# A change to a kernel

A Trainium2 kernel in raw Bass. Each change is traced through the code before it is run; then its result is given, and at the end why.

## The inputs

From the reference program:

~~~python
kernel_name = 'mk_xattn_ffn_d2_seqx_r4_db55a1'
~~~

The reference program's inputs, by name, type and shape:

~~~text
x: float32 [4, 1024, 256]
ctx_1024: float32 [4, 77, 256]
L0_xattn_Wg: float32 [256, 256]
L0_xattn_bg: float32 [256]
L0_xattn_Wo: float32 [256, 256]
L0_xattn_bo: float32 [256]
L0_ffn_W: float32 [8, 256, 256]
L0_ffn_b: float32 [8, 256]
L0_ffn_logits: float32 [8]
L0_ffn_u: float32 [8]
L1_xattn_Wq: float32 [256, 1024]
L1_xattn_Wk: float32 [256, 1024]
L1_xattn_Wv: float32 [256, 1024]
L1_xattn_Wo: float32 [1024, 256]
L1_ffn_w_gate: float32 [1024, 256]
L1_ffn_w_up: float32 [1024, 256]
L1_ffn_w_down: float32 [256, 1024]
~~~

## The kernel

This version passes the check below. Parts that the changes do not touch are left out, as marked.

~~~python
from contextlib import ExitStack
import concourse.bass as bass
from concourse import mybir
F32 = mybir.dt.float32
F32R = mybir.dt.float32r
BF16 = mybir.dt.bfloat16
F16 = mybir.dt.float16
U32 = mybir.dt.uint32
ALU = mybir.AluOpType
ACT = mybir.ActivationFunctionType
AX = mybir.AxisListType.X
P = 128
B, S, D = 4, 1024, 256
DC = D // P
NB = B * S // P
BPB = S // P
KEYS = 77
H, HD = 16, 64
HK = H * KEYS
NCH = -(-HK // P)
PAIRS = H // 2
BANK = 512
HEAD_GROUPS = ((0, 6), (6, 12), (12, 16))
T_GROUPS = ((0, 4), (4, 8), (8, 10))
OPS = 8
INNER = 1024
IC = INNER // P
EPS = 1e-5
MASKED = -3.0e38
MAGIC = 1.5 * 2.0 ** 23
OFFSET_16 = 1536.0
MAGIC_16 = 2.0 ** 23 + (0x6400 + OFFSET_16 - 1024)
QMAX = 127.0
CLIP = 1e-5
PADV = P - 1
def wait(eng, sem, count):
    if not (isinstance(count, int) and count <= 0):
        eng.wait_ge(sem, count)
def overlaps(j):
    return [p for p in range(PAIRS) if 2 * KEYS * p < P * (j + 1) and 2 * KEYS * (p + 1) > P * j]
def build(nc, x, cT_in, a_wg, a_bg, a_wo, a_bo, f_w, f_b, f_logits, f_u,
          b_wqT, b_wk, b_wv, b_wo, w_gateT, w_upT, w_downT, out):
    ctx = ExitStack()
    with ctx:
        def sem(name):
            return ctx.enter_context(nc.semaphore(name))
        def alloc(stack, name, shape, dt=F32):
            return stack.enter_context(nc.sbuf_tensor(name, shape, dt))
# ... lines 49 to 70 left out
        b_all = alloc(ctx, "b_all", [P, NB])
        abs_sum = alloc(ctx, "abs_sum", [P, 4])
        w_sum = alloc(ctx, "w_sum", [P, 4])
        w_mean = alloc(ctx, "w_mean", [P, 4])
        w_inv = alloc(ctx, "w_inv", [P, 4])
        with ExitStack() as ffn:
            wq_b = {n: alloc(ffn, f"wq_{n}", [P, 2 * INNER], BF16) for n in ("g", "u", "d")}
            raw = {n: alloc(ffn, f"raw_{n}", [P, 2 * INNER]) for n in ("g", "u", "d")}
            wtmp = alloc(ffn, "wtmp", [P, 2 * INNER])
            wtmp_b = alloc(ffn, "wtmp_b", [P, 2 * INNER], BF16)
        FFN_BYTES = 3 * 2 * INNER * 2 + 3 * 2 * INNER * 4 + 2 * INNER * 6
        assert FFN_BYTES <= (B - 1) * 2 * DC * HK * 4
        ab = ExitStack()
        with ExitStack() as early:
            wk_hi = alloc(early, "wk_hi", [P, DC, H * HD], F32R)
            wv_hi = alloc(early, "wv_hi", [P, DC, H * HD], F32R)
        m_all = alloc(ab, "m_all", [P, B, 2, DC, HK], F32R)
        m_hi, m_lo = m_all[:, :, 0], m_all[:, :, 1]
# ... lines 89 to 91 left out
        before = ExitStack()
# ... lines 93 to 182 left out
        bank = [ctx.enter_context(nc.psum_tensor(f"bank{i}", [P, BANK], F32)) for i in range(8)]
        split_hi, split_lo, ld_c, ld_a, ld_pick, ld_k, ld_q, ld_v, ld_wo, ld_sel, ld_ffn = (
            sem(n) for n in ("split_hi", "split_lo", "ld_c", "ld_a", "ld_pick", "ld_k", "ld_q", "ld_v", "ld_wo", "ld_sel", "ld_ffn"))
        st_out = [sem("st_even"), sem("st_odd")]
        ld_x = [sem(f"ld_x{b}") for b in range(B)]
        consts, dve_seq, picked_ok, pick_ln, pick_z = (sem(n) for n in ("consts", "dve_seq", "picked_ok", "pick_ln", "pick_z"))
        nz_ok, cnt_ok, mask_ok, k_gate, cwo_ok = (sem(n) for n in ("nz_ok", "cnt_ok", "mask_ok", "k_gate", "cwo_ok"))
        prep_mm, prep_hi, prep_lo, sel_hi = (sem(n) for n in ("prep_mm", "prep_hi", "prep_lo", "sel_hi"))
        phase = sem("phase")
        a_stats, a_mv, a_eps, a_rstd, a_xn, a_T, a_Thi, a_Tlo, a_sc, a_nmax, a_exp, a_eT, a_eThi, a_eTlo, a_rden, a_pv = (
            sem("a_" + n) for n in ("stats", "mv", "eps", "rstd", "xn", "T", "Thi", "Tlo", "sc", "nmax", "exp", "eT",
                                    "eThi", "eTlo", "rden", "pv"))
        a_shift, f_shift = sem("a_shift"), sem("f_shift")
        f_x1, f_stats, f_mv, f_eps, f_rstd, f_xn, f_bias, f_T, f_Thi, f_Tlo, f_mm, f_x2 = (
            sem("f_" + n) for n in ("x1", "stats", "mv", "eps", "rstd", "xn", "bias", "T", "Thi", "Tlo", "mm", "x2"))
        b_stats, b_mv, b_eps, b_rstd, b_xn, b_T, b_Thi, b_Tlo, b_pv, b_x3 = (
            sem("b_" + n) for n in ("stats", "mv", "eps", "rstd", "xn", "T", "Thi", "Tlo", "pv", "x3"))
# ... lines 200 to 202 left out
        b_sc, b_nmax, b_exp = sem("b_sc"), sem("b_nmax"), sem("b_exp")
        b_pT, b_pThi, b_pTlo = sem("b_pT"), sem("b_pThi"), sem("b_pTlo")
        e_pad, v_zero, v_pair, vw_mm, vw_hi, vw_lo = (sem(n) for n in ("e_pad", "v_zero", "v_pair", "vw_mm", "vw_hi", "vw_lo"))
        w_abs, w_summed, w_ready = sem("w_abs"), sem("w_summed"), sem("w_ready")
        c_scales, c_qt, c_T, c_qT, c_hmax, c_c2, c_r2, c_sy, c_sh, c_hqf, c_hT, c_hqT, c_dn, c_y = (
            sem("c_" + n) for n in ("scales", "qt", "T", "qT", "hmax", "c2", "r2", "sy", "sh", "hqf",
                                    "hT", "hqT", "dn", "y"))
        c_silu, c_h = sem("c_silu"), sem("c_h")
        c_gu = sem("c_gu")
        UNROLL = 4
        def pipeline(eng, step, depth, lead=0, first=0, last=NB):
            start = first + depth + 2
            count = (last - lead - start) // UNROLL * UNROLL
            for t in range(first - lead, start):
                step(t, t % 2, lambda k, t=t: first <= t - k < last)
            with eng.Fori(0, count // UNROLL) as i:
                for j in range(UNROLL):
                    step(i * UNROLL + start + j, (start + j) % 2, lambda k: True)
            for t in range(start + count, last + depth):
                step(t, t % 2, lambda k, t=t: first <= t - k < last)
        def stage_b(eng, step, at_batch, batches=range(1, B)):
            def steps(t):
                for j in range(UNROLL):
                    step(t + j, (j + 1) % 2, lambda k: True)
            for t in range(7):
                if t == 3 and 0 in batches:
                    at_batch(0)
                step(t, t % 2, lambda k, t=t: t >= k)
            with eng.Fori(0, 4 // UNROLL) as i:
                steps(i * UNROLL + 7)
            with eng.Fori(0, B - 2) as b:
                at_batch(b + 1)
                with eng.Fori(0, BPB // UNROLL) as i:
                    steps(b * BPB + i * UNROLL + BPB + 3)
            if B - 1 in batches:
                at_batch(B - 1)
            for t in range((B - 1) * BPB + 3, NB + 5):
                step(t, t % 2, lambda k, t=t: t - k < NB)
        def slot4(t, k):
            return slots4[(id4[0] - k) % 4]
        slots4, id4 = [0, 1, 2, 3], [0]
        def pipeline4(eng, step, depth, last=NB):
            start = -(-depth // 4) * 4
            for t in range(start):
                id4[0] = t % 4
                step(t, t % 2, lambda k, t=t: 0 <= t - k < last)
            with eng.Fori(0, (last - start) // 4) as n:
                t = n * 4 + start
                for i in range(4):
                    id4[0] = i
                    step(t + i, i % 2, lambda k: True)
            for t in range(last, last + depth):
                id4[0] = t % 4
                step(t, t % 2, lambda k, t=t: 0 <= t - k < last)
        def wait_apart(eng, *needs):
            counts = [(sem_, n if isinstance(n, int) else eng.compute_val(n)) for sem_, n in needs]
            eng.wait_ge(consts, 4)
            for sem_, n in counts:
                wait(eng, sem_, n)
        FIRST_VALUES = {-1: range(0, 2), 0: range(2, 4), 1: range(4, 6), 2: range(6, 8), 3: range(8, NCH)}
        T_SUM = (B - 1) * BPB + 8
        def batch_of(g):
            return g // BPB
        def block(tile, g):
            return tile[:, bass.ds(g, 1), :].rearrange("p o d -> p (o d)")
        N_GATE, N_CWO, N_K, N_V, N_M = DC, B, PAIRS, PAIRS, DC * H
        FIRST_CWO = N_GATE
        FIRST_K = FIRST_CWO + N_CWO
        FIRST_V = FIRST_K + N_K
        FIRST_M = FIRST_V + N_V
        N_PREP = FIRST_M + N_M
        def low_parts(n):
            return min(n, FIRST_V) + min(max(n - FIRST_M, 0), N_M)
        HALF_W, HALF_P = H * HD // 2, PAIRS // 2
        SPLITS = [(cT_hi[:, :, :], cT_lo[:, :, :], cT[:, :, :], ld_c)]
# ... lines 278 to 282 left out
        OF_K, OF_V, OF_Q = 1, 3, 5
        PREP_BANKS = 7
        blk = ctx.enter_context(nc.Block())
        @blk.sync
        def _(sp):
            sp.dma_start(cT[:, :, :], cT_in.rearrange("(c p) n -> p c n", p=P)).then_inc(ld_c, 16)
            sp.dma_start(wg0[:, :, :], a_wg.rearrange("(c p) n -> p c n", p=P)).then_inc(ld_a, 16)
            with nc.allow_non_contiguous_dma(reason="256 biases, once"):
                sp.dma_start(bg[:, :], a_bg.rearrange("(c p) -> p c", p=P)).then_inc(ld_a, 16)
            sp.dma_start(wo0[:, :, :], a_wo.rearrange("(c p) n -> p c n", p=P)).then_inc(ld_a, 16)
            sp.dma_start(bo[:, :], a_bo.rearrange("(o n) -> o n", o=1).broadcast_to([KEYS, D])).then_inc(ld_a, 16)
            sp.dma_start(logit[:, :], f_logits.rearrange("(o n) -> o n", o=1)).then_inc(ld_pick, 16)
            sp.dma_start(uni[:, :], f_u.rearrange("(o n) -> o n", o=1)).then_inc(ld_pick, 16)
            sp.dma_start(wk[:, :, :], b_wk.rearrange("(c p) n -> p c n", p=P)).then_inc(ld_k, 16)
            sp.dma_start(wv[:, :, :], b_wv.rearrange("(c p) n -> p c n", p=P)).then_inc(ld_v, 16)
            sp.dma_start(wqT[:, :, :], b_wqT.rearrange("(c p) n -> p c n", p=P)).then_inc(ld_q, 16)
            xb = x.rearrange("b (g p) d -> b p g d", p=P)
            sp.dma_start(xs[:, 0:BPB, :], xb[0]).then_inc(ld_x[0], 16)
            sp.dma_start(wo1[:, :, :], b_wo.rearrange("(c p) n -> p c n", p=P)).then_inc(ld_wo, 16)
            sp.wait_ge(picked_ok, 1)
            op = sp.value_load(picked[0:1, 0:1], min_val=0, max_val=OPS - 1)
            sp.dma_start(wsel[:, :, :], f_w[bass.ds(op, 1), :, :].rearrange("o (c p) n -> p (o c) n", p=P)).then_inc(ld_sel, 16)
            sp.dma_start(bsel[:, :], f_b[bass.ds(op, 1), :].broadcast_to([P, D])).then_inc(ld_sel, 16)
            sp.wait_ge(prep_mm, N_PREP)
            for b in range(1, B):
                sp.dma_start(xs[:, b * BPB:(b + 1) * BPB, :], xb[b]).then_inc(ld_x[b], 16)
            sp.wait_ge(b_sc, 3 * (B - 1) * BPB)
            for n, src in (("g", w_gateT), ("u", w_upT), ("d", w_downT)):
                sp.dma_start(raw[n][:, :].rearrange("p (c n) -> p c n", n=src.shape[1]),
                             src.rearrange("(c p) n -> p c n", p=P)).then_inc(ld_ffn, 16)
            outb = out.rearrange("b (g p) d -> (b g) p d", p=P)
            with sp.Fori(0, NB // 2) as i:
                for q in range(2):
                    sp.wait_ge(c_y, i * 2 + q + 1)
                    sp.dma_start(outb[bass.ds(i * 2 + q, 1), :, :].rearrange("o p d -> (o p) d"), y[:, q, :]).then_inc(st_out[q], 16)
            for q in range(2):
                sp.wait_ge(st_out[q], 16 * (NB // 2))
        @blk.gpsimd
        def _(pool):
            gp = nc.gpsimd
            gp.memset(ident[:, :], 0.0).then_inc(consts, 1)
            gp.memset(mhalf[:, :], -0.5).then_inc(consts, 1)
            gp.memset(ones[:, :], 1.0).then_inc(consts, 1)
            gp.memset(ones_b[:, :], 1.0).then_inc(consts, 1)
# ... lines 327 to 331 left out
            def inverse_root(ready, mv, ve, rs, eps_done, done, free, g, par):
                wait_apart(pool, (ready, g + 1), *([(free, g - 1)] if free else []))
                gp.tensor_scalar(ve[:, par, :], mv[:, par, 1:2], EPS, 1.0, ALU.add, ALU.mult).then_inc(eps_done, 1)
                pool.wait_ge(eps_done, g + 1)
                gp.tensor_tensor(rs[:, par, :], ve[:, par, :], mhalf[:, :], ALU.pow).then_inc(done, 1)
            def norm_shift(mv, rs, sh, rstd_done, free, done, g, par):
                wait_apart(pool, (rstd_done, g + 1), (free, g - 1))
                gp.tensor_scalar(sh[:, par, :], mv[:, par, 0:1], rs[:, par, :], -1.0, ALU.mult, ALU.mult).then_inc(done, 1)
            pool.wait_ge(prep_mm, FIRST_M)
            gp.memset(pair_vT[:, :, :], 0.0).then_inc(v_zero, 1)
            def step_a(t, par, live):
                if live(7):
                    g = t - 7
                    pool.wait_ge(f_xn, g + 1)
                    if isinstance(g, int) and g == 0:
                        pool.wait_ge(ld_sel, 32)
                    gp.tensor_tensor(block(xs, g), block(xs, g), bsel[:, :], ALU.add).then_inc(f_bias, 1)
                if live(5):
                    inverse_root(f_mv, meanvar2, var_eps2, rstd2, f_eps, f_rstd, f_xn, t - 5, (par + 1) % 2)
                    norm_shift(meanvar2, rstd2, shift2, f_rstd, f_xn, f_shift, t - 5, (par + 1) % 2)
                if live(-1):
                    inverse_root(a_mv, meanvar, var_eps, rstd, a_eps, a_rstd, a_xn, t + 1, (par + 1) % 2)
                    norm_shift(meanvar, rstd, shift, a_rstd, a_xn, a_shift, t + 1, (par + 1) % 2)
            pipeline(pool, step_a, 9, lead=1)
            pool.drain().then_inc(phase, 1)
            pool.wait_ge(phase, 4)
            gp.memset(e[:, :, HK:NCH * P], 0.0).then_inc(e_pad, 1)
            pool.wait_ge(e_pad, 1)
            def pair_values(b):
                for half in range(2):
                    rows = slice(half * HD, (half + 1) * HD)
                    at = PADV + half * KEYS
                    gp.tensor_copy(pair_vT[rows, :, at:at + KEYS],
                                   vT[rows, :, bass.ds(b, 1), :].rearrange("p c o k -> p c (o k)")).then_inc(v_pair, 1)
                    wait_apart(pool, (v_pair, 2 * b + half + 1))
            def step_b(t, par, live):
                if live(4):
                    inverse_root(n_mv, meanvar3, var_eps3, rstd3, n_eps, n_rstd, None, t - 4, par)
                    norm_shift(meanvar3, rstd3, shift3, n_rstd, n_ab, n_shift, t - 4, par)
                if live(0):
                    inverse_root(b_mv, meanvar, var_eps, rstd, b_eps, b_rstd, None, t, par)
                if live(2):
                    g, q = t - 2, par
                    for i, (h0, h1) in enumerate(HEAD_GROUPS):
                        pool.wait_ge(b_rden, 3 * g + i + 1)
                        eh = e[:, q, h0 * KEYS:h1 * KEYS].rearrange("p (h k) -> p h k", k=KEYS)
                        gp.tensor_tensor(eh, eh, rden[:, q, h0:h1].rearrange("p (h o) -> p h o", o=1).broadcast_to(
                            [P, h1 - h0, KEYS]), ALU.mult).then_inc(b_norm, 1)
                if isinstance(t, int) and t == T_SUM:
                    pool.wait_ge(w_abs, 1)
                    gp.partition_all_reduce(w_sum[:, :], abs_sum[:, :], P, bass.bass_isa.ReduceOp.add).then_inc(w_summed, 1)
            stage_b(pool, step_b, lambda b: (pool.wait_ge(vw_mm, NCH * (b + 1)), pair_values(b + 1)), batches=range(B - 1))
            pool.drain().then_inc(phase, 1)
            def step_c(t, par, live):
                if live(3):
                    g, q = t - 3, (par + 1) % 2
                    up = s_up[:, slot4(t, 3), :]
                    wait_apart(pool, (c_r2, g + 1), (c_hqf, g - 1))
                    gp.tensor_scalar(s_h[:, q, 0:1], r2[:, q, :], up, QMAX, ALU.mult, ALU.mult).then_inc(c_sh, 1)
                    wait_apart(pool, (c_sh, g + 1), (c_hT, g - 1))
                    gp.tensor_scalar(hq_f[:, q, :], h[:, q, :], s_h[:, q, 0:1], MAGIC_16, ALU.mult, ALU.add).then_inc(c_hqf, 1)
            pipeline4(pool, step_c, 6)
        @blk.tensor
        def _(pe):
            mm = nc.tensor.matmul
            def split_mm(o, a_hi, a_lo, c_hi, c_lo, start, stop):
                mm(o, a_hi, c_hi, start=start, stop=False)
                mm(o, a_hi, c_lo, start=False, stop=False)
                return mm(o, a_lo, c_hi, start=False, stop=stop)
# ... lines 401 to 448 left out
            def value_out(b, chunks=range(NCH), banks=(4, 5, 6)):
                pe.wait_ge(v_pair, 2 * b + 2)
                for j in chunks:
                    if j < 3:
                        wait(pe, b_pTlo, 3 * BPB * b)
                        wait(pe, b_pThi, 3 * BPB * b)
                    else:
                        pe.wait_ge(vw_hi, NCH * b + j - 2)
                        pe.wait_ge(vw_lo, NCH * b + j - 2)
                    ps = overlaps(j)
                    for p in ps:
                        at = P * j - 2 * KEYS * p + PADV
                        last = mm(bank[banks[j % 3]][:, 0:D], pair_vT[:, p, at:at + P], wo1[:, p, :],
                                  start=p == ps[0], stop=p == ps[-1])
                    last.then_inc(vw_mm, 1)
                if NCH - 1 in chunks:
                    wait_apart(pe, (vw_hi, NCH * (b + 1)), (vw_lo, NCH * (b + 1)))
# ... lines 466 to 469 left out
            COPIES = 3
            def step_a(t, par, live):
# ... lines 472 to 500 left out
                if live(2):
# ... lines 502 to 505 left out
                    for c in range(DC):
                        gates = [gt[:, bass.ds(b, 1), c, :].broadcast_to([P, COPIES, KEYS + 1]) for gt in (gate_hi, gate_lo)]
                        last = split_mm(SC[:, 0:COPIES * (KEYS + 1)], xT_hi[:, q, c, :], xT_lo[:, q, c, :],
                                        gates[0], gates[1], c == 0, c == DC - 1)
                    last.then_inc(a_sc, 1)
                if live(4):
                    g, q = t - 4, par
                    pe.wait_ge(a_eTlo, g + 1)
                    wait(pe, f_x1, g)
                    b = batch_of(g)
                    split_mm(PV[:, 0:D], e0T_hi[:, q, :], e0T_lo[:, q, :],
                             cwo_hi[:, bass.ds(b, 1), :].rearrange("p o d -> p (o d)"),
                             cwo_lo[:, bass.ds(b, 1), :].rearrange("p o d -> p (o d)"), True, True).then_inc(a_pv, 1)
                if isinstance(t, int) and t in FIRST_VALUES:
                    value_out(0, FIRST_VALUES[t], (4, 5, 7))
            pipeline(pe, step_a, 9, lead=1)
            pe.drain().then_inc(phase, 1)
            pe.wait_ge(phase, 4)
            XT, SCB, PT, OB = bank[0], bank[1:4], bank[4:7], bank[7]
            def scores(g, q, b, i):
                h0, h1 = HEAD_GROUPS[i]
                w = (h1 - h0) * KEYS
                wait_apart(pe, (b_exp, 3 * g - 2 + i))
                mrow = mask_row[0:1, bass.ds(b, 1), :].broadcast_to([1, h1 - h0, KEYS])
                mm(SCB[i][:, 0:w], ones_b[0:1, :], mrow, start=True, stop=False)
                for c in range(DC):
                    ms = [m[:, bass.ds(b, 1), c, h0 * KEYS:h1 * KEYS].rearrange("p o d -> p (o d)") for m in (m_hi, m_lo)]
                    last = split_mm(SCB[i][:, 0:w], xT_hi[:, q, c, :], xT_lo[:, q, c, :], ms[0], ms[1], False, c == DC - 1)
                last.then_inc(b_sc, 1)
            def step_b(t, par, live):
                if live(2):
                    pe.wait_ge(b_Tlo, t - 1)
                    scores(t - 2, par, batch_of(t - 2), 0)
                if live(3):
                    g, q = t - 3, (par + 1) % 2
                    if isinstance(g, int) and g == 0:
                        pe.wait_ge(e_pad, 1)
                    wait(pe, b_pTlo, 3 * g)
                    for i, (j0, j1) in enumerate(T_GROUPS):
                        pe.wait_ge(b_norm, 3 * g + min(i + 2, 3))
                        for j in range(j0, j1):
                            last = nc.tensor.transpose(PT[i][:, (j - j0) * P:(j - j0 + 1) * P],
                                                       e[:, q, j * P:(j + 1) * P], ident[:, :])
                        last.then_inc(b_pT, 1)
                if live(2):
                    scores(t - 2, par, batch_of(t - 2), 1)
                    scores(t - 2, par, batch_of(t - 2), 2)
                if live(1):
                    g, q = t - 1, (par + 1) % 2
                    pe.wait_ge(b_xn, g + 1)
                    wait(pe, b_Tlo, g)
                    for c in range(DC):
                        last = nc.tensor.transpose(XT[:, c * P:(c + 1) * P], xn[:, q, c * P:(c + 1) * P], ident[:, :])
                    last.then_inc(b_T, 1)
                if live(3):
                    g = t - 3
                    wait(pe, b_x3, g)
                    for i, (j0, j1) in enumerate(T_GROUPS):
                        pe.wait_ge(b_pTlo, 3 * g + 1 + i)
                        for j in range(j0, j1):
                            last = split_mm(OB[:, 0:D], pT_hi[:, j, :], pT_lo[:, j, :], vwo_hi[:, j, :], vwo_lo[:, j, :],
                                            j == 0, j == NCH - 1)
                    last.then_inc(b_pv, 1)
            stage_b(pe, step_b, value_out)
            pe.drain().then_inc(phase, 1)
            pe.wait_ge(phase, 8)
            XQ, GU, HT, YB = bank[0], bank[1:5], [bank[i][:, :].bitcast(F16) for i in (5, 6)], bank[7]
            pe.wait_ge(w_ready, 3)
            wg = wq_b["g"][:, :].rearrange("p (c n) -> p c n", c=DC)
            wu = wq_b["u"][:, :].rearrange("p (c n) -> p c n", c=DC)
            wd = wq_b["d"][:, :].rearrange("p (c n) -> p c n", c=IC)
            def step_c(t, par, live):
                if live(1):
                    g, q = t - 1, (par + 1) % 2
                    pe.wait_ge(c_qt, g + 1)
                    wait(pe, c_qT, g)
                    for c in range(DC):
                        last = nc.tensor.transpose(XQ[:, c * P:(c + 1) * P], q_t[:, q, c * P:(c + 1) * P], ident[:, :])
                    last.then_inc(c_T, 1)
                if live(2):
                    g, q = t - 2, par
                    pe.wait_ge(c_qT, g + 1)
                    for i in range(4):
                        w, half = (wg, wu)[i % 2], i // 2
                        wait(pe, c_h, 2 * (g - 1) + half + 1)
                        for c in range(DC):
                            last = mm(GU[i][:, :], qT[:, q, c, :], w[:, c, half * BANK:(half + 1) * BANK],
                                      start=c == 0, stop=c == DC - 1)
                        last.then_inc(c_gu, 1)
                if live(4):
                    g, q = t - 4, par
                    pe.wait_ge(c_hqf, g + 1)
                    low = hq_f[:, q, :].bitcast(F16).rearrange("p (n two) -> p n two", two=2)[:, :, 0]
                    wait(pe, c_hqT, g - 1)
                    for j in range(IC):
                        last = nc.tensor.transpose(HT[q][:, j * P:(j + 1) * P], low[:, j * P:(j + 1) * P], ident_h[:, :])
                    last.then_inc(c_hT, 1)
                if live(5):
                    g, q = t - 5, (par + 1) % 2
                    pe.wait_ge(c_hqT, g + 1)
                    wait(pe, c_y, g)
                    for j in range(IC):
                        last = mm(YB[:, 0:D], hqT[:, q, j, :], wd[:, j, :], start=j == 0, stop=j == IC - 1)
                    last.then_inc(c_dn, 1)
            pipeline4(pe, step_c, 6)
        @blk.scalar
        def _(act):
            sc = nc.scalar
            def split_high(first, last):
                for i in range(first, last):
                    act.wait_ge(SPLITS[i][3], 16)
# ... lines 617 to 669 left out
            def take_hi(T_sem, bank_, dst, done, free, g, q, w):
                act.wait_ge(T_sem, g + 1)
                if free is not None:
                    wait(act, free, g - 1)
                sc.activation(dst[:, q, :, :].rearrange("p c n -> p (c n)"), bank_[:, 0:w], ACT.Copy).then_inc(done, 1)
            def normed(src, rs, sh, dst, ready, free, done, g, q):
                act.wait_ge(ready, g + 1)
                wait(act, free, g - 1)
                sc.activation(dst[:, q, :], src, ACT.Identity, scale=rs[:, q, :], bias=sh[:, q, :]).then_inc(done, 1)
            def value_hi(b, chunks=range(NCH), banks=(4, 5, 6)):
                for j in chunks:
                    act.wait_ge(vw_mm, NCH * b + j + 1)
                    if j == 0:
                        wait(act, b_pv, BPB * b)
                    sc.activation(vwo_hi[:, j, :], bank[banks[j % 3]][:, 0:D], ACT.Copy).then_inc(vw_hi, 1)
            def step_a(t, par, live):
                if live(7):
                    normed(block(xs, t - 7), rstd2, shift2, xn2, f_shift, f_T, f_xn, t - 7, (par + 1) % 2)
                if live(1):
                    normed(block(xs, t - 1), rstd, shift, xn, a_shift, a_T, a_xn, t - 1, (par + 1) % 2)
                if live(3):
                    g, q = t - 3, (par + 1) % 2
                    act.wait_ge(a_nmax, g + 1)
                    wait(act, a_eT, g - 1)
                    wait(act, a_rden, g - 1)
                    sc.activation(e0[:, q, :], bank[1][:, 0:KEYS], ACT.Exp, bias=nmax0[:, q, :],
                                  accum_out=den0[:, q, :]).then_inc(a_exp, 1)
                if live(7):
                    take_hi(f_T, bank[(4, 7)[(par + 1) % 2]], x2T_hi, f_Thi, f_mm, t - 7, (par + 1) % 2, D)
                if live(1):
                    take_hi(a_T, bank[(0, 6)[(par + 1) % 2]], xT_hi, a_Thi, a_sc, t - 1, (par + 1) % 2, D)
                if live(3):
                    g, q = t - 3, (par + 1) % 2
                    act.wait_ge(a_eT, g + 1)
                    wait(act, a_pv, g - 1)
                    sc.activation(e0T_hi[:, q, :], bank[2][0:KEYS, 0:P], ACT.Copy).then_inc(a_eThi, 1)
                if isinstance(t, int) and t in FIRST_VALUES:
                    value_hi(0, FIRST_VALUES[t], (4, 5, 7))
            pipeline(act, step_a, 9, lead=1)
            act.drain().then_inc(phase, 1)
            act.wait_ge(phase, 4)
            def exp_group(g, q, i):
                h0, h1 = HEAD_GROUPS[i]
                act.wait_ge(b_nmax, 3 * g + i + 1)
                for hh in range(h0, h1):
                    last = sc.activation(e[:, q, hh * KEYS:(hh + 1) * KEYS], bank[1 + i][:, (hh - h0) * KEYS:(hh - h0 + 1) * KEYS],
                                         ACT.Exp, bias=nmax[:, q, hh:hh + 1], accum_out=den[:, q, hh:hh + 1])
                last.then_inc(b_exp, 1)
            def step_b(t, par, live):
                if live(5):
                    normed(block(xs, t - 5), rstd3, shift3, xn3, n_shift, n_amax, n_xn, t - 5, (par + 1) % 2)
                if live(3):
                    g = t - 3
                    wait(act, b_pv, g)
                    for i, (j0, j1) in enumerate(T_GROUPS):
                        act.wait_ge(b_pT, 3 * g + i + 1)
                        sc.activation(pT_hi[:, j0:j1, :].rearrange("p c n -> p (c n)"), bank[4 + i][:, 0:(j1 - j0) * P],
                                      ACT.Copy).then_inc(b_pThi, 1)
                if live(2):
                    wait(act, b_pT, 3 * (t - 3))
                    exp_group(t - 2, par, 0)
                    exp_group(t - 2, par, 1)
                if live(1):
                    wait(act, b_sc, 3 * (t - 2))
                    take_hi(b_T, bank[0], xT_hi, b_Thi, None, t - 1, (par + 1) % 2, D)
                if live(2):
                    exp_group(t - 2, par, 2)
            stage_b(act, step_b, value_hi)
            act.drain().then_inc(phase, 1)
            act.wait_ge(phase, 8)
            def step_c(t, par, live):
                if live(0):
                    g, q = t, par
                    wait(act, c_T, g - 1)
                    sc.activation(q_t[:, q, :], block(xs, g), ACT.Identity, scale=a_all[:, bass.ds(g, 1)],
                                  bias=b_all[:, bass.ds(g, 1)]).then_inc(c_qt, 1)
                if live(2):
                    g, q = t - 2, par
                    act.wait_ge(c_scales, 2 * g + 2)
                    wait(act, c_h, 2 * (g - 1))
                    for half in range(2):
                        act.wait_ge(c_gu, 4 * g + 2 * half + 1)
                        sc.activation(silu[:, q, half * BANK:(half + 1) * BANK], bank[1 + 2 * half][:, :], ACT.Silu,
                                      scale=s_gate[:, slot4(t, 2), :]).then_inc(c_silu, 1)
                if live(4):
                    g, q = t - 4, par
                    wait(act, c_dn, g - 1)
                    act.wait_ge(c_hT, g + 1)
                    sc.activation(hqT[:, q, :, :].rearrange("p c n -> p (c n)"), bank[5 + q][:, :].bitcast(F16),
                                  ACT.Copy, bias=-OFFSET_16).then_inc(c_hqT, 1)
                if live(0):
                    g, q = t, par
                    if isinstance(g, int) and g == 0:
                        act.wait_ge(w_ready, 1)
                    wait(act, c_sh, g - 3)
                    for s_, w in ((s_gate, 0), (s_up, 1)):
                        sc.activation(s_[:, slot4(t, 0), :], c1_all[:, bass.ds(g, 1)], ACT.Copy,
                                      scale=w_mean[:, w:w + 1]).then_inc(c_scales, 1)
                if live(3):
                    g, q = t - 3, (par + 1) % 2
                    act.wait_ge(c_c2, g + 1)
                    wait(act, c_y, g - 3)
                    sc.activation(s_y[:, slot4(t, 3), :], c2[:, q, :], ACT.Copy, scale=w_mean[:, 3:4]).then_inc(c_sy, 1)
            pipeline4(act, step_c, 6)
        @blk.vector
        def _(dve):
            v = nc.vector
            seq = [0]
            def chain(ins):
                seq[0] += 1
                ins.then_inc(dve_seq, 1)
                dve.wait_ge(dve_seq, seq[0])
            dve.wait_ge(ld_c, 16)
            v.tensor_scalar(nonzero[:, :, :], cT[:, :, :], 0.0, None, ALU.not_equal).then_inc(nz_ok, 1)
            def split_low(first, last):
                for i in range(first, last):
                    dve.wait_ge(split_hi, i + 1)
# ... lines 787 to 836 left out
            def normed(dst, src, mv, rs, rstd_sem, T_sem, done, g, q):
                dve.wait_ge(rstd_sem, g + 1)
                wait(dve, T_sem, g - 1)
                return v.tensor_scalar(dst[:, q, :], src, mv[:, q, 0:1], rs[:, q, :], ALU.subtract, ALU.mult).then_inc(done, 1)
# ... lines 841 to 844 left out
            def value_lo(b, chunks=range(NCH), banks=(4, 5, 6)):
                for j in chunks:
                    if j == 0:
                        wait(dve, b_pv, BPB * b)
                    dve.wait_ge(vw_hi, NCH * b + j + 1)
                    v.tensor_tensor(vwo_lo[:, j, :], bank[banks[j % 3]][:, 0:D], vwo_hi[:, j, :].bitcast(F32),
                                    ALU.subtract).then_inc(vw_lo, 1)
            def step_a(t, par, live):
# ... lines 853 to 896 left out
                if live(-1):
                    g, q = t + 1, (par + 1) % 2
                    wait_apart(dve, (a_stats, g + 1), (a_shift, g - 1))
                    v.bn_aggr(meanvar[:, q, :], stats[:, q, :]).then_inc(a_mv, 1)
                if live(4):
                    g, q = t - 4, par
                    dve.wait_ge(a_exp, g + 1)
                    wait(dve, f_x1, g - 1)
                    v.reciprocal(rden0[:, q, :], den0[:, q, :]).then_inc(a_rden, 1)
                if isinstance(t, int) and t in FIRST_VALUES:
                    value_lo(0, FIRST_VALUES[t], (4, 5, 7))
            pipeline(dve, step_a, 9, lead=1)
            dve.drain().then_inc(phase, 1)
            dve.wait_ge(phase, 4)
            names = ("g", "u", "d")
            def weights(t):
                i = t - (T_SUM - 3)
                if 0 <= i < 3:
                    if i == 0:
                        dve.wait_ge(ld_ffn, 48)
                    v.tensor_reduce(abs_sum[:, i:i + 1], raw[names[i]][:, :], axis=AX, op=ALU.add, apply_absolute_value=True)
                    if i == 2:
                        v.memset(abs_sum[:, 3:4], 1.0).then_inc(w_abs, 1)
                i = t - (T_SUM + 1)
                if 0 <= i < 3:
                    if i == 0:
                        dve.wait_ge(w_summed, 1)
                        chain(v.tensor_scalar(w_mean[:, :], w_sum[:, :], 1.0 / (D * INNER), CLIP, ALU.mult, ALU.max))
                        chain(v.reciprocal(w_inv[:, :], w_mean[:, :]))
                        chain(v.tensor_scalar(w_mean[:, 3:4], w_mean[:, 2:3], 1.0 / QMAX, None, ALU.mult))
                    chain(v.tensor_scalar(wtmp[:, :], raw[names[i]][:, :], w_inv[:, i:i + 1], MAGIC, ALU.mult, ALU.add))
                    chain(v.tensor_scalar(wtmp_b[:, :], wtmp[:, :], MAGIC, 1.0, ALU.subtract, ALU.min))
                    v.tensor_scalar(wq_b[names[i]][:, :], wtmp_b[:, :], -1.0, None, ALU.max).then_inc(w_ready, 1)
            def head_max(g, q, i):
                h0, h1 = HEAD_GROUPS[i]
                dve.wait_ge(b_sc, 3 * g + i + 1)
                v.tensor_reduce(nmax[:, q, h0:h1], bank[1 + i][:, 0:(h1 - h0) * KEYS].rearrange("p (h k) -> p h k", k=KEYS),
                                axis=AX, op=ALU.max, negate=True).then_inc(b_nmax, 1)
            def head_reciprocal(g, q, i):
                h0, h1 = HEAD_GROUPS[i]
                dve.wait_ge(b_exp, 3 * g + i + 1)
                v.reciprocal(rden[:, q, h0:h1], den[:, q, h0:h1]).then_inc(b_rden, 1)
            def step_b(t, par, live):
# ... lines 940 to 981 left out
                if live(5):
                    g, q = t - 5, (par + 1) % 2
                    dve.wait_ge(n_r1, g + 1)
                    v.tensor_tensor(a_all[:, bass.ds(g, 1)], rstd3[:, q, :], r1[:, q, :], ALU.mult)
                    v.tensor_tensor(b_all[:, bass.ds(g, 1)], shift3[:, q, :], r1[:, q, :], ALU.mult).then_inc(n_ab, 1)
                if live(2):
                    head_reciprocal(g2, q2, 1)
                if live(1):
                    g, q = t - 1, (par + 1) % 2
                    wait(dve, b_sc, 3 * (g - 1))
                    take_lo(b_Thi, bank[0], xT_hi, xT_lo, b_Tlo, g, q)
                if live(0):
                    normed(xn, block(xs, t), meanvar, rstd, b_rstd, b_T, b_xn, t, par)
                if live(2):
                    head_reciprocal(g2, q2, 2)
                if live(3):
                    g = t - 3
                    dve.wait_ge(b_pv, g + 1)
                    v.tensor_tensor(block(xs, g), bank[7][:, 0:D], block(xs, g), ALU.add).then_inc(b_x3, 1)
                if isinstance(t, int):
                    weights(t)
            stage_b(dve, step_b, value_lo)
            dve.drain().then_inc(phase, 1)
            dve.wait_ge(phase, 8)
            def step_c(t, par, live):
                if live(3):
                    g, q = t - 3, (par + 1) % 2
                    dve.wait_ge(c_hmax, g + 1)
                    dve.wait_ge(c_scales, 2 * g + 2)
                    wait(dve, c_sh, g - 1)
                    wait(dve, c_sy, g - 1)
                    v.tensor_scalar(c2[:, q, :], hmax[:, q, :], s_up[:, slot4(t, 3), :], CLIP, ALU.mult, ALU.max).then_inc(c_c2, 1)
                if live(1):
                    g, q = t - 1, (par + 1) % 2
                    dve.wait_ge(c_T, g + 1)
                    wait(dve, c_gu, 4 * (g - 1))
                    v.tensor_scalar(qT[:, q, :, :].rearrange("p c n -> p (c n)"), bank[0][:, 0:D], MAGIC, MAGIC,
                                    ALU.add, ALU.subtract).then_inc(c_qT, 1)
                if live(3):
                    g, q = t - 3, (par + 1) % 2
                    dve.wait_ge(c_c2, g + 1)
                    v.reciprocal(r2[:, q, :], c2[:, q, :]).then_inc(c_r2, 1)
                if live(6):
                    g, q = t - 6, par
                    dve.wait_ge(c_dn, g + 1)
                    dve.wait_ge(c_sy, g + 1)
                    if not isinstance(g, int) or g >= 2:
                        dve.wait_ge(st_out[q], 8 * (g - q))
                    v.scalar_tensor_tensor(out=y[:, q, :], in0=bank[7][:, 0:D], scalar=s_y[:, slot4(t, 6), :], in1=block(xs, g),
                                           op0=ALU.mult, op1=ALU.add).then_inc(c_y, 1)
                if live(2):
                    g, q = t - 2, par
                    wait(dve, c_hqf, g - 1)
                    for half in range(2):
                        cols = slice(half * BANK, (half + 1) * BANK)
                        dve.wait_ge(c_gu, 4 * g + 2 * half + 2)
                        dve.wait_ge(c_silu, 2 * g + half + 1)
                        v.tensor_tensor(h[:, q, cols], bank[2 + 2 * half][:, :], silu[:, q, cols], ALU.mult).then_inc(c_h, 1)
                    dve.wait_ge(c_h, 2 * g + 2)
                    v.tensor_reduce(hmax[:, q, :], h[:, q, :], axis=AX, op=ALU.max, apply_absolute_value=True).then_inc(c_hmax, 1)
            pipeline4(dve, step_c, 6)
def kernel(**inputs):
    import numpy as np
    import concourse.bacc as bacc
    from concourse.bass_utils import run_bass_kernel_spmd
    def arr(name):
        return np.asarray(inputs[name])
# ... lines 1049 to 1061 left out
    aps = [nc.dram_tensor(n, a.shape, F32, kind="ExternalInput").ap() for n, a in arrays.items()]
    out = nc.dram_tensor("out_0", (B, S, D), F32, kind="ExternalOutput").ap()
# ... lines 1064 to 1066 left out
~~~

## The check

Each version is built for the chip and then run in the instruction-level simulator with its race detector on. The run must end, and the outputs must be finite and agree with the reference within bounds. A version can fail by a data race, a semaphore race, a deadlock, NaN or inf, wrong values, a read of memory that it has not written, or a refusal by the build. The simulator fills memory that was never written with NaN and refuses most reads of bytes that still belong to an earlier tile.

## Change 1, to the kernel above

~~~diff
--- before.py
+++ after.py
@@ -74,12 +74,13 @@
         w_mean = alloc(ctx, "w_mean", [P, 4])
         w_inv = alloc(ctx, "w_inv", [P, 4])
         with ExitStack() as ffn:
+            raw = {n: alloc(ffn, f"raw_{n}", [P, 2 * INNER]) for n in ("g", "u", "d")}
+            wtmp = alloc(ffn, "wtmp", [P, INNER])
+            wtmp_b = alloc(ffn, "wtmp_b", [P, INNER], BF16)
             wq_b = {n: alloc(ffn, f"wq_{n}", [P, 2 * INNER], BF16) for n in ("g", "u", "d")}
-            raw = {n: alloc(ffn, f"raw_{n}", [P, 2 * INNER]) for n in ("g", "u", "d")}
-            wtmp = alloc(ffn, "wtmp", [P, 2 * INNER])
-            wtmp_b = alloc(ffn, "wtmp_b", [P, 2 * INNER], BF16)
-        FFN_BYTES = 3 * 2 * INNER * 2 + 3 * 2 * INNER * 4 + 2 * INNER * 6
-        assert FFN_BYTES <= (B - 1) * 2 * DC * HK * 4
+        M_BYTES = 2 * DC * HK * 4
+        FFN_BYTES = 3 * 2 * INNER * (4 + 2) + INNER * 6
+        assert 3 * 2 * INNER * 4 <= (B - 2) * M_BYTES and FFN_BYTES <= (B - 1) * M_BYTES
         ab = ExitStack()
         with ExitStack() as early:
             wk_hi = alloc(early, "wk_hi", [P, DC, H * HD], F32R)
@@ -188,7 +189,6 @@
         consts, dve_seq, picked_ok, pick_ln, pick_z = (sem(n) for n in ("consts", "dve_seq", "picked_ok", "pick_ln", "pick_z"))
         nz_ok, cnt_ok, mask_ok, k_gate, cwo_ok = (sem(n) for n in ("nz_ok", "cnt_ok", "mask_ok", "k_gate", "cwo_ok"))
         prep_mm, prep_hi, prep_lo, sel_hi = (sem(n) for n in ("prep_mm", "prep_hi", "prep_lo", "sel_hi"))
-        phase = sem("phase")
         a_stats, a_mv, a_eps, a_rstd, a_xn, a_T, a_Thi, a_Tlo, a_sc, a_nmax, a_exp, a_eT, a_eThi, a_eTlo, a_rden, a_pv = (
             sem("a_" + n) for n in ("stats", "mv", "eps", "rstd", "xn", "T", "Thi", "Tlo", "sc", "nmax", "exp", "eT",
                                     "eThi", "eTlo", "rden", "pv"))
@@ -210,7 +210,7 @@
         c_silu, c_h = sem("c_silu"), sem("c_h")
         c_gu = sem("c_gu")
         UNROLL = 4
-        def pipeline(eng, step, depth, lead=0, first=0, last=NB):
+        def pipeline(eng, step, depth, until, lead=0, first=0, last=NB):
             start = first + depth + 2
             count = (last - lead - start) // UNROLL * UNROLL
             for t in range(first - lead, start):
@@ -218,13 +218,47 @@
             with eng.Fori(0, count // UNROLL) as i:
                 for j in range(UNROLL):
                     step(i * UNROLL + start + j, (start + j) % 2, lambda k: True)
-            for t in range(start + count, last + depth):
+            for t in range(start + count, until):
                 step(t, t % 2, lambda k, t=t: first <= t - k < last)
+        def slot4(t, k):
+            return slots4[(id4[0] - k) % 4]
+        slots4, id4 = [0, 1, 2, 3], [0]
+        A_END, B_END, C_DEPTH = NB + 9, NB + 5, 6
+        B_IN = {NB + 2: (0,), NB + 3: (1,), NB + 4: (2,)}
+        C_IN = {NB + 1: (0, 1), NB + 2: (2,), NB + 3: (3,), NB + 4: (4,)}
+        B_READY, C_READY = 3, 5
+        def live_at(t):
+            return lambda k: 0 <= t - k < NB
+        def wait_all(eng, needs):
+            for sem_, count in needs:
+                eng.wait_ge(sem_, count)
+        def into_b(eng, step_a, step_b, before=None):
+            for t in range(NB + 2, A_END):
+                step_a(t, t % 2, live_at(t))
+                for u in B_IN.get(t, ()):
+                    if u == 0:
+                        wait_all(eng, ((a_shift, NB), (a_T, NB), (a_Tlo, NB), (a_sc, NB), (a_exp, NB)))
+                    if u == 2:
+                        wait_all(eng, ((a_eTlo, NB), (a_pv, NB), (f_x1, NB)))
+                        if before:
+                            before()
+                    step_b(u, u % 2, live_at(u))
+            wait_all(eng, ((f_Tlo, NB), (f_mm, NB), (f_bias, NB), (f_x2, NB)))
+        def into_c(eng, step_b, step_c):
+            for t in range(NB + 1, B_END):
+                step_b(t, t % 2, live_at(t))
+                for u in C_IN[t]:
+                    if u == 0:
+                        wait_all(eng, ((b_sc, 3 * NB), (b_exp, 3 * NB), (b_Tlo, NB)))
+                    if u == 2:
+                        wait_all(eng, ((b_pTlo, 3 * NB), (b_x3, NB)))
+                    id4[0] = u % 4
+                    step_c(u, u % 2, live_at(u))
         def stage_b(eng, step, at_batch, batches=range(1, B)):
             def steps(t):
                 for j in range(UNROLL):
                     step(t + j, (j + 1) % 2, lambda k: True)
-            for t in range(7):
+            for t in range(B_READY, 7):
                 if t == 3 and 0 in batches:
                     at_batch(0)
                 step(t, t % 2, lambda k, t=t: t >= k)
@@ -236,14 +270,11 @@
                     steps(b * BPB + i * UNROLL + BPB + 3)
             if B - 1 in batches:
                 at_batch(B - 1)
-            for t in range((B - 1) * BPB + 3, NB + 5):
+            for t in range((B - 1) * BPB + 3, NB + 1):
                 step(t, t % 2, lambda k, t=t: t - k < NB)
-        def slot4(t, k):
-            return slots4[(id4[0] - k) % 4]
-        slots4, id4 = [0, 1, 2, 3], [0]
         def pipeline4(eng, step, depth, last=NB):
             start = -(-depth // 4) * 4
-            for t in range(start):
+            for t in range(C_READY, start):
                 id4[0] = t % 4
                 step(t, t % 2, lambda k, t=t: 0 <= t - k < last)
             with eng.Fori(0, (last - start) // 4) as n:
@@ -260,7 +291,7 @@
             for sem_, n in counts:
                 wait(eng, sem_, n)
         FIRST_VALUES = {-1: range(0, 2), 0: range(2, 4), 1: range(4, 6), 2: range(6, 8), 3: range(8, NCH)}
-        T_SUM = (B - 1) * BPB + 8
+        T_SUM = (B - 1) * BPB + 6
         def batch_of(g):
             return g // BPB
         def block(tile, g):
@@ -306,7 +337,7 @@
             sp.wait_ge(prep_mm, N_PREP)
             for b in range(1, B):
                 sp.dma_start(xs[:, b * BPB:(b + 1) * BPB, :], xb[b]).then_inc(ld_x[b], 16)
-            sp.wait_ge(b_sc, 3 * (B - 1) * BPB)
+            sp.wait_ge(b_sc, 3 * (B - 2) * BPB)
             for n, src in (("g", w_gateT), ("u", w_upT), ("d", w_downT)):
                 sp.dma_start(raw[n][:, :].rearrange("p (c n) -> p c n", n=src.shape[1]),
                              src.rearrange("(c p) n -> p c n", p=P)).then_inc(ld_ffn, 16)
@@ -352,11 +383,10 @@
                 if live(-1):
                     inverse_root(a_mv, meanvar, var_eps, rstd, a_eps, a_rstd, a_xn, t + 1, (par + 1) % 2)
                     norm_shift(meanvar, rstd, shift, a_rstd, a_xn, a_shift, t + 1, (par + 1) % 2)
-            pipeline(pool, step_a, 9, lead=1)
-            pool.drain().then_inc(phase, 1)
-            pool.wait_ge(phase, 4)
-            gp.memset(e[:, :, HK:NCH * P], 0.0).then_inc(e_pad, 1)
-            pool.wait_ge(e_pad, 1)
+            pipeline(pool, step_a, 9, NB + 2, lead=1)
+            def pad_probabilities():
+                gp.memset(e[:, :, HK:NCH * P], 0.0).then_inc(e_pad, 1)
+                pool.wait_ge(e_pad, 1)
             def pair_values(b):
                 for half in range(2):
                     rows = slice(half * HD, (half + 1) * HD)
@@ -380,8 +410,8 @@
                 if isinstance(t, int) and t == T_SUM:
                     pool.wait_ge(w_abs, 1)
                     gp.partition_all_reduce(w_sum[:, :], abs_sum[:, :], P, bass.bass_isa.ReduceOp.add).then_inc(w_summed, 1)
+            into_b(pool, step_a, step_b, pad_probabilities)
             stage_b(pool, step_b, lambda b: (pool.wait_ge(vw_mm, NCH * (b + 1)), pair_values(b + 1)), batches=range(B - 1))
-            pool.drain().then_inc(phase, 1)
             def step_c(t, par, live):
                 if live(3):
                     g, q = t - 3, (par + 1) % 2
@@ -390,6 +420,7 @@
                     gp.tensor_scalar(s_h[:, q, 0:1], r2[:, q, :], up, QMAX, ALU.mult, ALU.mult).then_inc(c_sh, 1)
                     wait_apart(pool, (c_sh, g + 1), (c_hT, g - 1))
                     gp.tensor_scalar(hq_f[:, q, :], h[:, q, :], s_h[:, q, 0:1], MAGIC_16, ALU.mult, ALU.add).then_inc(c_hqf, 1)
+            into_c(pool, step_b, step_c)
             pipeline4(pool, step_c, 6)
         @blk.tensor
         def _(pe):
@@ -518,9 +549,7 @@
                              cwo_lo[:, bass.ds(b, 1), :].rearrange("p o d -> p (o d)"), True, True).then_inc(a_pv, 1)
                 if isinstance(t, int) and t in FIRST_VALUES:
                     value_out(0, FIRST_VALUES[t], (4, 5, 7))
-            pipeline(pe, step_a, 9, lead=1)
-            pe.drain().then_inc(phase, 1)
-            pe.wait_ge(phase, 4)
+            pipeline(pe, step_a, 9, NB + 2, lead=1)
             XT, SCB, PT, OB = bank[0], bank[1:4], bank[4:7], bank[7]
             def scores(g, q, b, i):
                 h0, h1 = HEAD_GROUPS[i]
@@ -566,11 +595,9 @@
                             last = split_mm(OB[:, 0:D], pT_hi[:, j, :], pT_lo[:, j, :], vwo_hi[:, j, :], vwo_lo[:, j, :],
                                             j == 0, j == NCH - 1)
                     last.then_inc(b_pv, 1)
+            into_b(pe, step_a, step_b)
             stage_b(pe, step_b, value_out)
-            pe.drain().then_inc(phase, 1)
-            pe.wait_ge(phase, 8)
             XQ, GU, HT, YB = bank[0], bank[1:5], [bank[i][:, :].bitcast(F16) for i in (5, 6)], bank[7]
-            pe.wait_ge(w_ready, 3)
             wg = wq_b["g"][:, :].rearrange("p (c n) -> p c n", c=DC)
             wu = wq_b["u"][:, :].rearrange("p (c n) -> p c n", c=DC)
             wd = wq_b["d"][:, :].rearrange("p (c n) -> p c n", c=IC)
@@ -585,6 +612,8 @@
                 if live(2):
                     g, q = t - 2, par
                     pe.wait_ge(c_qT, g + 1)
+                    if isinstance(g, int) and g == 0:
+                        pe.wait_ge(w_ready, 6)
                     for i in range(4):
                         w, half = (wg, wu)[i % 2], i // 2
                         wait(pe, c_h, 2 * (g - 1) + half + 1)
@@ -607,6 +636,7 @@
                     for j in range(IC):
                         last = mm(YB[:, 0:D], hqT[:, q, j, :], wd[:, j, :], start=j == 0, stop=j == IC - 1)
                     last.then_inc(c_dn, 1)
+            into_c(pe, step_b, step_c)
             pipeline4(pe, step_c, 6)
         @blk.scalar
         def _(act):
@@ -705,9 +735,7 @@
                     sc.activation(e0T_hi[:, q, :], bank[2][0:KEYS, 0:P], ACT.Copy).then_inc(a_eThi, 1)
                 if isinstance(t, int) and t in FIRST_VALUES:
                     value_hi(0, FIRST_VALUES[t], (4, 5, 7))
-            pipeline(act, step_a, 9, lead=1)
-            act.drain().then_inc(phase, 1)
-            act.wait_ge(phase, 4)
+            pipeline(act, step_a, 9, NB + 2, lead=1)
             def exp_group(g, q, i):
                 h0, h1 = HEAD_GROUPS[i]
                 act.wait_ge(b_nmax, 3 * g + i + 1)
@@ -734,9 +762,8 @@
                     take_hi(b_T, bank[0], xT_hi, b_Thi, None, t - 1, (par + 1) % 2, D)
                 if live(2):
                     exp_group(t - 2, par, 2)
+            into_b(act, step_a, step_b)
             stage_b(act, step_b, value_hi)
-            act.drain().then_inc(phase, 1)
-            act.wait_ge(phase, 8)
             def step_c(t, par, live):
                 if live(0):
                     g, q = t, par
@@ -770,6 +797,7 @@
                     act.wait_ge(c_c2, g + 1)
                     wait(act, c_y, g - 3)
                     sc.activation(s_y[:, slot4(t, 3), :], c2[:, q, :], ACT.Copy, scale=w_mean[:, 3:4]).then_inc(c_sy, 1)
+            into_c(act, step_b, step_c)
             pipeline4(act, step_c, 6)
         @blk.vector
         def _(dve):
@@ -905,9 +933,7 @@
                     v.reciprocal(rden0[:, q, :], den0[:, q, :]).then_inc(a_rden, 1)
                 if isinstance(t, int) and t in FIRST_VALUES:
                     value_lo(0, FIRST_VALUES[t], (4, 5, 7))
-            pipeline(dve, step_a, 9, lead=1)
-            dve.drain().then_inc(phase, 1)
-            dve.wait_ge(phase, 4)
+            pipeline(dve, step_a, 9, NB + 2, lead=1)
             names = ("g", "u", "d")
             def weights(t):
                 i = t - (T_SUM - 3)
@@ -917,16 +943,16 @@
                     v.tensor_reduce(abs_sum[:, i:i + 1], raw[names[i]][:, :], axis=AX, op=ALU.add, apply_absolute_value=True)
                     if i == 2:
                         v.memset(abs_sum[:, 3:4], 1.0).then_inc(w_abs, 1)
-                i = t - (T_SUM + 1)
-                if 0 <= i < 3:
+                for i in range(2 * (t - T_SUM - 1), 2 * (t - T_SUM)) if T_SUM < t <= T_SUM + 3 else ():
                     if i == 0:
                         dve.wait_ge(w_summed, 1)
                         chain(v.tensor_scalar(w_mean[:, :], w_sum[:, :], 1.0 / (D * INNER), CLIP, ALU.mult, ALU.max))
                         chain(v.reciprocal(w_inv[:, :], w_mean[:, :]))
                         chain(v.tensor_scalar(w_mean[:, 3:4], w_mean[:, 2:3], 1.0 / QMAX, None, ALU.mult))
-                    chain(v.tensor_scalar(wtmp[:, :], raw[names[i]][:, :], w_inv[:, i:i + 1], MAGIC, ALU.mult, ALU.add))
+                    n, cols = i // 2, slice(i % 2 * INNER, i % 2 * INNER + INNER)
+                    chain(v.tensor_scalar(wtmp[:, :], raw[names[n]][:, cols], w_inv[:, n:n + 1], MAGIC, ALU.mult, ALU.add))
                     chain(v.tensor_scalar(wtmp_b[:, :], wtmp[:, :], MAGIC, 1.0, ALU.subtract, ALU.min))
-                    v.tensor_scalar(wq_b[names[i]][:, :], wtmp_b[:, :], -1.0, None, ALU.max).then_inc(w_ready, 1)
+                    v.tensor_scalar(wq_b[names[n]][:, cols], wtmp_b[:, :], -1.0, None, ALU.max).then_inc(w_ready, 1)
             def head_max(g, q, i):
                 h0, h1 = HEAD_GROUPS[i]
                 dve.wait_ge(b_sc, 3 * g + i + 1)
@@ -994,15 +1020,14 @@
                     normed(xn, block(xs, t), meanvar, rstd, b_rstd, b_T, b_xn, t, par)
                 if live(2):
                     head_reciprocal(g2, q2, 2)
+                if isinstance(t, int):
+                    weights(t)
                 if live(3):
                     g = t - 3
                     dve.wait_ge(b_pv, g + 1)
                     v.tensor_tensor(block(xs, g), bank[7][:, 0:D], block(xs, g), ALU.add).then_inc(b_x3, 1)
-                if isinstance(t, int):
-                    weights(t)
+            into_b(dve, step_a, step_b)
             stage_b(dve, step_b, value_lo)
-            dve.drain().then_inc(phase, 1)
-            dve.wait_ge(phase, 8)
             def step_c(t, par, live):
                 if live(3):
                     g, q = t - 3, (par + 1) % 2
@@ -1039,6 +1064,7 @@
                         v.tensor_tensor(h[:, q, cols], bank[2 + 2 * half][:, :], silu[:, q, cols], ALU.mult).then_inc(c_h, 1)
                     dve.wait_ge(c_h, 2 * g + 2)
                     v.tensor_reduce(hmax[:, q, :], h[:, q, :], axis=AX, op=ALU.max, apply_absolute_value=True).then_inc(c_hmax, 1)
+            into_c(dve, step_b, step_c)
             pipeline4(dve, step_c, 6)
 def kernel(**inputs):
     import numpy as np
~~~

### Trace

1. The hunks, in order.
- `ffn` allocation: `raw` moves first, `wtmp` and `wtmp_b` are halved, `wq_b` goes last, and the bound on `raw` in the assert is new.
- `phase` is removed, with its drains and waits on four compute engines.
- `pipeline` gets `until`. `into_b`, `into_c`, `B_IN` and `C_IN` are new. `stage_b` starts at 3 and ends before NB+1; `pipeline4` starts at 5.
- `T_SUM` goes from 32 to 30. The SP wait on `b_sc` goes from 72 to 48.
- Pool: the pad memset becomes `pad_probabilities`.
- PE: `w_ready` 3 becomes 6 and moves into `step_c` at g 0.
- DVE: `weights` works in six halves and moves ahead of the `b_x3` add.

2. Are all trips still issued once? For stage A, start = 11 and count = (32-1-11)//4*4 = 20. The loop gives 11..30, the tail 31..33, and `into_b` 34..40. For stage B, `into_b` gives 0, 1, 2; `stage_b` gives 3..6, the loop 7..10, the batches 11..18 and 19..26, the tail 27..32; `into_c` gives 33..36. For stage C, `into_c` gives 0,1 / 2 / 3 / 4, then 5..7, 8..31 and 32..37. `id4[0] = u % 4` is set before each early C step. None is missing or doubled.

3. Does the weight data land on live `m_all`? One batch is 2*2*1232*4 = 19712 bytes. `raw` takes 0..24576, `wtmp` to 28672, `wtmp_b` to 30720, `wq_b` to 43008. Batches 0 and 1 end at 39424, batch 2 at 59136. The first DMA follows `sp.wait_ge(b_sc, 3 * (B - 2) * BPB)` = 48. Each g adds three on PE in order, so 48 means g 0..15 have been read; `raw` lies wholly inside those batches. `wtmp`, `wtmp_b` and `wq_b` are written by DVE from t = 31, where `head_max` has already waited on `b_sc` for g 29, past batch 2's last g, 23. Batch 3 starts at 59136 and is untouched.

4. Weight schedule. At t = 27, 28, 29 the three sums run, the first after `ld_ffn` 48; these are unrolled integers. Pool at t = 30 waits `w_abs` 1 and reduces. DVE at t = 31 waits `w_summed`, then i = 0,1; t = 32 gives 2,3; t = 33 gives 4,5. Columns are 0:1024 or 1024:2048, with n = i//2, so all three matrices are complete. `w_ready` ends at 6, and t = 33 falls inside `into_c`, before C step 0 on DVE. PE asks for 6 at C step 2. Can `wtmp_b` be overwritten while its final operation reads it? The next `wtmp` operation is chained before the next `wtmp_b` write, and the Trainium skill (PSUM page) gives the VectorE queue as strict FIFO; the chained later completion stands between. Act reads `w_mean` after `w_ready` 1, which follows the three chained operations.

5. Can the fence at B step 0 block? After A step 34 every engine waits for `a_shift`, `a_T`, `a_Tlo`, `a_sc` and `a_exp` at 32. `a_sc` for g 31 is PE's step 33 (`live(2)`); `a_exp` is Act's step 34 (`live(3)`). Pool's `a_shift` and Act's `a_Thi` are earlier. At u = 2, `a_pv` comes from step 35 and `f_x1` must precede Pool's `live(5)` use of `f_mv`, hence by 36. The last fence follows step 40, after `f_bias` at 39. Every engine interleaves A and B in the same order, so no wait reaches forward past printed producers.

6. Storage at B steps 0..2. `xn` was read by PE's transpose, covered by `a_T`; `rstd` and `shift` were read by Act's `normed`, covered because a completed `a_T` follows `a_xn`. `xT_hi` and `xT_lo` are covered by `a_sc`. Bank 0 is freed by `a_Tlo`. Step 2 writes banks 1, 2 and 3: bank 1's reader is finished by `a_exp`, and bank 2's reader by `a_eTlo`. Bank 3 is not visibly named in A; the bindings of PV and the FFN result are left out. If bank 3 is PV, `f_x1` 32 closes it. Banks 4 to 7 wait for step 3, after the full closing fence.

7. The pad memset runs after the u = 2 fence and ends by `pool.wait_ge(e_pad, 1)`; PE still waits `e_pad` at its g 0 transposes. Act writes only columns below HK. Which A buffers, if any, share bytes with `e` is in left-out lines.

8. Progress of B steps 0..2: step 1's `b_sc` waits are non-positive. Step 2's `b_exp` needs on PE are -2, -1, 0. `b_Tlo` 1 came from step 1. `b_rden` on Pool follows DVE's reciprocals and Act's exps within that step.

9. Entry to C. The fence at u = 0 asks `b_sc` and `b_exp` 96, produced in step 33, and `b_Tlo` 32 from step 32. XQ is bank 0, freed by `b_Tlo`. GU takes banks 1..4 at C step 2, after `b_pTlo` 96 and `b_x3` 32, both step 34. `b_x3` also implies that bank 7 was read. As far as is visible, steps 35 and 36 hold only the printed `live(5)` work and Pool's `live(4)`, no bank among them.

10. Does Act read `a_all` too early now that the drain is gone? Pool's `norm_shift` waits `n_ab` at g-1, and Act's `normed` waits `n_shift` g+1. After step 33 Act knows `n_ab` ≥ 27; block 0 is safe. For blocks 30 and 31, DVE issues `n_ab` 32 in step 36, before its C step 4. Act's later `c_gu` waits depend on PE's `c_qT` waits, whose DVE producers came after it in the FIFO. Closed.

11. Moving `weights` ahead of `b_x3`: at t = 31 DVE waits on Pool's step 30, which needs `b_rden` for g 28 and `n_mv` for g 26, both DVE work already issued. PE's wait on `b_x3` is delayed but feeds nothing that this Pool step needs. No cycle.

12. Weighing. No printed line shows a fault. The riskiest new access is the scores write to banks 1..3 in B step 2, with A steps 37..40 still to come; `wait_all(eng, ((a_eTlo, NB), (a_pv, NB), (f_x1, NB)))` closes it as far as is visible. The weight overlay is closed by `b_sc` 48. Remaining risk is aliasing in left-out allocations, which would show as a data race or as a refused read of bytes that belong to another tile. The forecast is a pass.

Verdict before the run: it passes the check (chance of passing: 77 in 100).

### Result

The version passed the check.

## Why change 1 passed

A near version deadlocked:

~~~text
DeadlockException: Deadlock detected!
simulate(): machine quiescent with 12 timeline(s) still parked — deadlock:
  Core 0: PE waits for DVE, DVE waits for PE.
  The program has branches, so an instruction said to be still to come may never run.
  Core 0: PE is stuck at I-4236 (EventSemaphore, just before kernel.py:561): w_ready (Sem197) is 4 and must be >= 6. DVE I-8577 (TensorScalarPtr, kernel.py:956) would add 1, but comes 22 instructions after I-8539, where DVE is stuck; 1 more instruction would add to it.
[cut]
~~~

From that version to this one:

~~~diff
--- before.py
+++ after.py
@@ -228,5 +228,5 @@
         C_IN = {NB + 1: (0, 1), NB + 2: (2,), NB + 3: (3,), NB + 4: (4,)}
         B_READY, C_READY = 3, 5
-        def live_at(t, depth=99):
+        def live_at(t):
             return lambda k: 0 <= t - k < NB
         def wait_all(eng, needs):
@@ -247,9 +247,7 @@
         def into_c(eng, step_b, step_c):
             for t in range(NB + 1, B_END):
-                if t > NB + 1:
-                    step_b(t, t % 2, live_at(t))
+                step_b(t, t % 2, live_at(t))
                 for u in C_IN[t]:
                     if u == 0:
-                        step_b(t, t % 2, live_at(t))
                         wait_all(eng, ((b_sc, 3 * NB), (b_exp, 3 * NB), (b_Tlo, NB)))
                     if u == 2:
@@ -601,5 +599,4 @@
             stage_b(pe, step_b, value_out)
             XQ, GU, HT, YB = bank[0], bank[1:5], [bank[i][:, :].bitcast(F16) for i in (5, 6)], bank[7]
-            pe.wait_ge(w_ready, 6)
             wg = wq_b["g"][:, :].rearrange("p (c n) -> p c n", c=DC)
             wu = wq_b["u"][:, :].rearrange("p (c n) -> p c n", c=DC)
@@ -616,4 +613,6 @@
                     g, q = t - 2, par
                     pe.wait_ge(c_qT, g + 1)
+                    if isinstance(g, int) and g == 0:
+                        pe.wait_ge(w_ready, 6)
                     for i in range(4):
                         w, half = (wg, wu)[i % 2], i // 2
~~~

The easiest place to break is PE's demand for finished weights. DVE issues the last two of six `w_ready` increments inside its `step_b(33)`: `weights` runs i = 4, 5 there. Steps 31 and 32 give only 4.

In the near version, `pe.wait_ge(w_ready, 6)` stood before `into_c`, so PE stopped before its own `step_b(33)`, which issues the scores for g = 31. The message shows PE with `w_ready` at 4 needing 6, and DVE stuck 22 instructions before I-8577. The semaphore holding DVE is not printed. The call of `head_max` and the setting of `g2` are left out, but the printed `head_reciprocal(g2, q2, 2)` under `live(2)` stands before `weights(t)`. It waits on `b_exp`, which through Act's wait on `b_nmax` and the `dve.wait_ge(b_sc, 3 * g + i + 1)` in `head_max` needs PE's scores for the same g, 31 at step 33.

Here the wait sits in `step_c` under `g == 0`. PE reaches it at C step 2, after its `step_b(33)` and `step_b(34)`. DVE can therefore finish step 33, while the wait still precedes the first matmul that reads `wg`.

The original kernel waited for `w_ready` 3 only after all of PE's B steps, with DVE's B steps closed by `phase`. The deciding rule comes from the code and the message: a queue may not wait for an increment that follows a result the same queue has yet to issue.

On a chip. No chip run of this version is shown, and a pass in the simulator leaves that open.

The trace in hindsight. Step 4 came nearest: it puts `w_ready` 6 in t = 33 and PE's wait at C step 2. It never asked whether DVE's step 33 needs PE's step 33; step 9 supplies that half with `b_sc` "produced in step 33". The cycle was thus ruled out only in pieces.

Step 5 is false in "after `f_bias` at 39": `live(7)` with g = t-7 reaches g = 31 at step 38. The fence conclusion stands. Step 12 says too much in "The weight overlay is closed by `b_sc` 48": that count covers `raw`, while `wq_b` ends at 43008, inside batch 2, and rests on the later DVE waits that step 3 names.

Step 6's bank 3, step 7's sharing with `e`, and step 9's "only the printed `live(5)` work" rest on left-out lines. The pass shows no race reported there; it does not show which unseen line orders them.

To carry over. When stages are interleaved and a phase barrier goes, place each cross-stage wait only after the waiting engine has issued everything the producer needs to reach the increment waited for, and check that it still precedes the first use.
